# A change to a kernel

A Trainium2 kernel in Tile. Each change is traced through the code before it is run; then its result is given, and at the end why.

## The inputs

The reference program's inputs, by name, type and shape:

~~~text
L0_attn_x: float32 [4, 512, 256]
L0_attn_W_K: float32 [16, 128, 256]
L0_attn_W_Q: float32 [16, 128, 256]
L0_attn_W_V: float32 [16, 128, 256]
L0_attn_W_O: float32 [256, 2048]
L0_ffn_down_w: float32 [256, 128]
L0_ffn_down_b: float32 [128]
L0_ffn_up_w: float32 [128, 256]
L0_ffn_up_b: float32 [256]
L0_ffn_router_w: float32 [256, 8]
L0_ffn_router_b: float32 [8]
L0_ffn_shared_w1: float32 [128, 128]
L0_ffn_shared_b1: float32 [128]
L0_ffn_shared_w2: float32 [128, 128]
L0_ffn_shared_b2: float32 [128]
L0_ffn_core_w: float32 [256, 256]
L0_ffn_core_b: float32 [256]
L0_ffn_e0_w1: float32 [128, 128]
L0_ffn_e0_b1: float32 [128]
L0_ffn_e0_w2: float32 [128, 128]
L0_ffn_e0_b2: float32 [128]
L0_ffn_e1_w1: float32 [128, 256]
L0_ffn_e1_b1: float32 [256]
L0_ffn_e1_w2: float32 [256, 128]
L0_ffn_e1_b2: float32 [128]
L0_ffn_e2_w1: float32 [128, 384]
L0_ffn_e2_b1: float32 [384]
L0_ffn_e2_w2: float32 [384, 128]
L0_ffn_e2_b2: float32 [128]
L0_ffn_e3_w1: float32 [128, 512]
L0_ffn_e3_b1: float32 [512]
L0_ffn_e3_w2: float32 [512, 128]
L0_ffn_e3_b2: float32 [128]
L0_ffn_e4_w1: float32 [128, 128]
L0_ffn_e4_b1: float32 [128]
L0_ffn_e4_w2: float32 [128, 128]
L0_ffn_e4_b2: float32 [128]
L0_ffn_e5_w1: float32 [128, 256]
L0_ffn_e5_b1: float32 [256]
L0_ffn_e5_w2: float32 [256, 128]
L0_ffn_e5_b2: float32 [128]
L0_ffn_e6_w1: float32 [128, 384]
L0_ffn_e6_b1: float32 [384]
L0_ffn_e6_w2: float32 [384, 128]
L0_ffn_e6_b2: float32 [128]
L0_ffn_e7_w1: float32 [128, 512]
L0_ffn_e7_b1: float32 [512]
L0_ffn_e7_w2: float32 [512, 128]
L0_ffn_e7_b2: float32 [128]
L0_c: float32 [4, 256]
L0_wmod: float32 [256, 1536]
~~~

## The kernel

This version passes the check below. Parts that the changes do not touch are left out, as marked.

~~~python
from contextlib import ExitStack
import numpy as np
import concourse.bass as bass
import concourse.tile as tile
from concourse import mybir
from concourse.bass import ts
from concourse.masks import make_causal_mask, make_identity
from concourse._compat import with_exitstack
F32 = mybir.dt.float32
F32R = mybir.dt.float32r
AF = mybir.ActivationFunctionType
ALU = mybir.AluOpType
AX = mybir.AxisListType
PSUM = bass.MemoryType.PSUM
P = 128
B, S, D = 4, 512, 256
H, DH = 16, 128
NT = S // P
DC = D // P
HG = 4
NG = H // HG
L = 128
HID = (128, 256, 384, 512, 128, 256, 384, 512)
E = len(HID)
NCH = sum(HID) // P
COST_LAMBDA = 1e-07
LN_EPS = 1e-05
SCALE = 1.0 / DH**0.5
MASKED = -1e10
BIG = 3e38
ORDER = (3, 2, 0, 6, 4, 5, 1, 7)
WHOLE = (1, 3, 6, 8, 11, 13, 16, 18)
PARTED = tuple(i for i in range(NCH) if i not in WHOLE)
PLACE = tuple(sum(HID[:e]) // P + c for e in ORDER for c in range(HID[e] // P))
def runs(blocks):
    out = []
    for x in blocks:
        if out and x == sum(out[-1]):
            out[-1][1] += 1
        else:
            out.append([x, 1])
    return out
N1, N2 = 0, NCH
UNITS = {
# ... lines 45 to 49 left out
    "whole": ([N2 + PLACE[i] for i in WHOLE], False),
    "shared": ([2 * NCH, 2 * NCH + 1], True),
    "up": ([2 * NCH + 2, 2 * NCH + 3], False),
    "core": (list(range(2 * NCH + 4, 2 * NCH + 8)), True),
    "down": ([2 * NCH + 8, 2 * NCH + 9], True),
}
C_B1, C_B2, C_DOWN = 0, NCH + 1, NCH + 1 + E + 1
C_END = C_DOWN + 1
R_ROUTER, R_COST, R_DESC = 2 * D, 2 * D + E, 2 * D + 2 * E
R_END = R_DESC + E
E_AT = (256, 0, 384, 768)
E_STEP = 384
E_END = 1280
R = 32
NB = P // R
PAIR_AT = (0, 4, 7, 9)
PAIRS = 10
X = PAIRS * R
X_LAST = PAIR_AT[NT - 1] * R
LAST_USE = {f"second{u}": PARTED[4 * u + 3] for u in range(len(PARTED) // 4)}
LAG = 3
FFN_LAG = 3
FFN_OUT = 6
FFN_CORE = (19, 20)
BEFORE3 = 4
EARLY = 2
TO_PART = tuple(u for u, (_, in_parts) in UNITS.items() if in_parts)
PART_AT = (7, 9, 11, 20, 22, 24, 26, 36, 38, 40, 42)
LATE_UNITS = (
    ("first3", "wu", 0),
    ("second2", "aTh", 2),
    ("first4", "wu", 4),
    ("core", "wu", 4),
    ("shared", "T", 5),
    ("up", "vf", 6),
)
@with_exitstack
def adaln_attention_moe_kernel(
    ctx: ExitStack,
    tc: tile.TileContext,
    x: bass.AP,
# ... lines 91 to 100 left out
):
    nc = tc.nc
    const = ctx.enter_context(tc.tile_pool(name="const", bufs=1))
    work = ctx.enter_context(tc.tile_pool(name="work", bufs=2))
    small = ctx.enter_context(tc.tile_pool(name="small", bufs=2))
    psum = ctx.enter_context(tc.tile_pool(name="psum", bufs=2, space=PSUM))
    dram = ctx.enter_context(tc.tile_pool(name="dram", bufs=1, space=bass.MemoryType.DRAM))
    def mm3(o, w, m, start: bool, stop: bool):
        (wh, wl), (mh, ml) = w, m
        nc.tensor.matmul(o, lhsT=wl, rhs=mh, start=start, stop=False)
        nc.tensor.matmul(o, lhsT=wh, rhs=ml, start=False, stop=False)
        nc.tensor.matmul(o, lhsT=wh, rhs=mh, start=False, stop=stop)
    def f32(a: bass.AP) -> bass.AP:
        return a.bitcast(F32)
    def rest(eng, lo, full, hi):
        return eng.tensor_tensor(lo, full, f32(hi), ALU.subtract)
    ctx.enter_context(tc.manual_schedule(engines={mybir.EngineType.PE}))
    xs = []
    for b in range(B):
        xs.append(const.tile([P, NT, D], F32, tag=f"x{b}", name=f"x{b}"))
    def load_x(b: int, pieces: int = 1):
        n = NT // pieces
        for i in range(pieces):
            r0 = b * S + i * n * P
            nc.sync.dma_start(
                xs[b][:, i * n : (i + 1) * n, :],
                x[r0 : r0 + n * P, :].rearrange("(t p) d -> p t d", p=P),
            )
    load_x(0, 2)
    cT = const.tile([P, DC, B], F32, tag="cT", name="cT")
    nc.sync.dma_start(cT, c_t.rearrange("(c p) b -> p c b", p=P))
    wm = {}
    def load_wm(n: int):
        for c in range(DC):
            tag = ("zh", "zl")[c]
            wm[n, c] = work.tile([P, 512], F32, tag=tag, name=f"wmod_{n}_{c}", bufs=3)
            nc.sync.dma_start(wm[n, c], wmod[ts(c, P), ts(n, 512)])
    def load_runs(to: bass.AP, src: list):
        at = 0
        for a in src:
            nc.sync.dma_start(to[:, at : at + a.shape[-1]], a)
            at += a.shape[-1]
    def load_unit(src, nm: str, early: bool = False):
        st = work.tile([P, 512], F32, tag="stage", name=f"st_{nm}")
        nc.sync.dma_start(st, src)
        u = const.tile([P, 2, 512], F32R, tag="wu", name=nm, bufs=10)
        hi, lo = u[:, 0], u[:, 1]
        if early:
            nc.scalar.copy(hi, st)
        else:
            nc.gpsimd.tensor_scalar(hi, st, 1.0, 1.0, ALU.mult, ALU.mult)
        rest(nc.gpsimd, lo, st, hi)
        return hi, lo
    def part(u, at: int, n: int):
        return u[0][:, at : at + n], u[1][:, at : at + n]
# ... lines 156 to 160 left out
    gb1 = const.tile([P, NCH], F32, tag="gb1", name="gb1")
    parts_d: dict[str, bass.AP] = {}
    wf_t: dict[str, bass.AP] = {}
    def wf_runs(u: str):
        return [wf[:, at * P : (at + n) * P] for at, n in runs(UNITS[u][0])]
    staged: dict[str, bass.AP] = {}
    def stage_wf(u: str):
        n = len(UNITS[u][0]) * P
        staged[u] = work.tile([P, 512], F32, tag="stage", name=f"st_wf_{u}")[:, :n]
        load_runs(staged[u], wf_runs(u))
    def part_wf(u: str):
        n = len(UNITS[u][0]) * P
        st = staged[u]
        d = parts_d[u] = dram.tile([P, 3, n], F32, tag=f"wfp_{u}", name=f"wfp_{u}")
        if u.startswith("second"):
            nc.sync.dma_start(d[:, 2, :], st)
        hi = work.tile([P, 512], F32R, tag="stage", name=f"hi_wf_{u}")[:, :n]
        nc.scalar.copy(hi, st)
        nc.sync.dma_start(d[:, 0, :], f32(hi))
        rest(nc.gpsimd, st.bitcast(F32R), st, hi)
        nc.sync.dma_start(d[:, 1, :], st)
    def load_wf(u: str, tag: str = "wu"):
        blocks, in_parts = UNITS[u]
        n = len(blocks) * P
        pool, bufs = (const, 10) if tag == "wu" else (work, 3 if tag == "vf" else 2)
        if not in_parts:
            wf_u[u] = pool.tile([P, n], F32, tag=tag, name=f"wf_{u}", bufs=bufs)
            load_runs(wf_u[u], wf_runs(u))
            return
        t = wf_t[u] = pool.tile([P, 2, 512], F32, tag=tag, name=f"wf_{u}", bufs=bufs)
        wf_u[u] = t[:, 0, :n].bitcast(F32R), t[:, 1, :n].bitcast(F32R)
        if u.startswith("second"):
            nc.sync.dma_start(t[:, 1, :n], parts_d[u][:, 2, :])
        else:
            load_parts(u)
    def load_parts(u: str):
        n = len(UNITS[u][0]) * P
        nc.sync.dma_start(wf_t[u][:, :, :n], parts_d[u][:, :2, :])
    sc_e = small.tile([P, DC, B], F32, bufs=1, tag="silu_e", name="sc_e")
# ... lines 200 to 202 left out
    sc = small.tile([P, DC, B], F32, bufs=1, tag="silu", name="sc")
    nc.vector.tensor_mul(sc, cT, sc_e)
    ct = const.tile([P, C_END], F32, tag="cols", name="cols")
# ... lines 206 to 217 left out
    rt = const.tile([P, R_END - R_ROUTER], F32, tag="rows", name="rows")
    nc.sync.dma_start(rt, rows[R_ROUTER:].partition_broadcast(P))
    router_w = const.tile([P, DC, 2 * E], F32, tag="router", name="router")
    nc.vector.memset(router_w, 0.0)
    nc.sync.dma_start(router_w[:, :, :E], router.rearrange("p (c n) -> p c n", n=E))
    minus_half = const.tile([P, NT], F32, tag="minus_half", name="minus_half")
    nc.gpsimd.memset(minus_half, -0.5)
    ident = const.tile([P, P], F32, tag="ident", name="ident")
    make_identity(nc, ident)
    mask = const.tile([P, NT, P], F32, tag="mask", name="mask")
# ... lines 228 to 230 left out
    def mod_w(c: int, f: int, n: int) -> bass.AP:
        return wm[f // 512, c][:, f % 512 : f % 512 + n]
    modT = const.tile([P, 8, B], F32, tag="modT", name="modT")
    def modulation(which: int):
        pt = psum.tile([P, 4, B], F32, tag="pj", name=f"pt_mod_{which}", bufs=3)
# ... lines 236 to 247 left out
    gates_d = dram.tile([B, 2, D], F32, tag="gates", name="gates_d")
    def make_gates():
        pm = psum.tile([B, 2, D], F32, tag="pj", name="pm", bufs=3)
# ... lines 251 to 259 left out
        g = work.tile([B, 2, D], F32, tag="kh", name="g_raw")
        nc.scalar.copy(g, pm)
        sgn = work.tile([B, 2, D], F32, tag="kl", name="g_sgn")
        nc.vector.tensor_scalar(sgn, g, 0.0, 2.0, ALU.is_ge, ALU.mult)
        mag = work.tile([B, 2, D], F32, tag="tmp", name="g_mag")
        nc.vector.tensor_scalar(mag, g, -1.0, None, ALU.mult)
        nc.vector.scalar_tensor_tensor(mag, mag, 0.25, g, op0=ALU.max, op1=ALU.max)
        gates = work.tile([B, 2, D], F32, tag="tmp", name="gates")
        nc.vector.scalar_tensor_tensor(gates, sgn, 1.0, mag, op0=ALU.subtract, op1=ALU.mult)
        nc.sync.dma_start(gates_d, gates)
    def gate_rows(b: int, which: int):
        t = const.tile([P, D], F32, tag=f"gate{b}", name=f"gate_{b}_{which}")
        nc.sync.dma_start(t, gates_d[b, which].partition_broadcast(P))
        return t
    def normed(b: int, which: int):
        st = small.tile([P, NT, 6], F32, tag="st", name=f"st_{b}_{which}")
        mv = small.tile([P, NT, 2], F32, tag="mv", name=f"mv_{b}_{which}")
        for t in range(NT):
            nc.vector.bn_stats(st[:, t, :], xs[b][:, t, :])
        for t in range(NT):
            nc.vector.bn_aggr(mv[:, t, :], st[:, t, :])
        rstd = small.tile([P, NT], F32, tag="rstd", name=f"rstd_{b}_{which}")
        nc.gpsimd.tensor_scalar(rstd, mv[:, :, 1], LN_EPS, 1.0, ALU.add, ALU.mult)
        nc.gpsimd.tensor_tensor(rstd, rstd, minus_half, ALU.pow)
        xn = work.tile([P, DC, NT, P], F32, tag="xn", name=f"xn_{b}_{which}", bufs=1)
        for t in range(NT):
            nc.vector.tensor_scalar(
                xn[:, :, t, :],
                xs[b][:, t, :].rearrange("p (c d) -> p c d", c=DC),
                mv[:, t, 0:1],
                rstd[:, t : t + 1],
                ALU.subtract,
                ALU.mult,
            )
        return xn
    recent: dict[str, mybir.Instruction] = {}
    xns: dict[tuple[int, int], bass.AP] = {}
    hT: dict[int, tuple] = {}
    h2T: dict[int, tuple] = {}
    def modulated(b: int, which: int):
        xn = xns[b, which]
        hi = const.tile([P, DC, S], F32R, tag=f"hTh{b}", name=f"hTh_{b}_{which}")
        lo = const.tile([P, DC, S], F32R, tag=f"hTl{b}", name=f"hTl_{b}_{which}")
        (h2T if which else hT)[b] = hi, lo
        first = not (b or which)
        whole = []
        for c in range(DC):
            ptr = psum.tile([P, S], F32, tag="pj", name=f"ptn_{b}_{which}_{c}", bufs=3)
            for t in range(NT):
                nc.tensor.transpose(ptr[:, ts(t, P)], xn[:, c, t, :], ident)
            scale = modT[:, 4 * which + 2 + c, b : b + 1]
            shift = modT[:, 4 * which + c, b : b + 1]
            if c and not first:
                nc.scalar.activation(ptr, ptr, AF.Identity, bias=shift, scale=scale)
            else:
                nc.vector.tensor_scalar(ptr, ptr, scale, shift, ALU.mult, ALU.add)
            whole.append(ptr)
            for d in (c,) if not first else range(DC) if c == DC - 1 else ():
                nc.scalar.copy(hi[:, d, :], whole[d])
                recent["norm"] = rest(nc.vector, lo[:, d, :], whole[d], hi[:, d, :]).ins
            yield
    gate_a: dict[int, bass.AP] = {}
    vs: dict[tuple[int, int], tuple] = {}
    def norm_batch(b: int, which: int):
        if which and b > 1:
            with tc.issue_after(recent["hidden"]):
                xns[b, which] = normed(b, which)
            return
        xns[b, which] = normed(b, which)
    def gate_attention(b: int):
        gate_a[b] = gate_rows(b, 0)
    def values(b: int, pr: int, u: int):
        hh, hl = hT[b]
        if u == 0:
            vs[b, pr] = (
                work.tile([P, NT - 1, 2 * DH], F32R, tag="vh", name=f"vh_{b}_{pr}", bufs=3),
                work.tile([P, NT - 1, 2 * DH], F32R, tag="vl", name=f"vl_{b}_{pr}", bufs=3),
                work.tile([P, 2 * DH], F32, tag="vf", name=f"vf_{b}_{pr}", bufs=3),
            )
        vh, vl, vf = vs[b, pr]
        pv = psum.tile([P, 2, 2 * DH], F32, tag="pj", name=f"pv_{b}_{pr}_{u}", bufs=3)
        for t in range(2):
            tok = ts(2 * u + t, P)
            for c in range(DC):
                mm3(
                    pv[:, t, :],
                    (hh[:, c, tok], hl[:, c, tok]),
                    part(wv_u[pr], c * 2 * DH, 2 * DH),
                    c == 0,
                    c == DC - 1,
                )
        n = 2 if u == 0 else 1
        s = slice(2 * u, 2 * u + n)
        nc.scalar.copy(vh[:, s, :], pv[:, :n, :])
        rest(nc.vector, vl[:, s, :], pv[:, :n, :], vh[:, s, :])
        if u:
            nc.scalar.copy(vf, pv[:, 1, :])
    def project(b: int, h: int, w: int):
        hh, hl = hT[b]
        nm = "qk"[w]
        pp = psum.tile([P, S], F32, tag="pj", name=f"p{nm}_{b}_{h}", bufs=3)
# ... lines 361 to 369 left out
        first = work.tile([P, P], F32, tag=f"{nm}f", name=f"{nm}f_{b}_{h}")
        hi = work.tile([P, S - f], F32R, tag=f"{nm}h", name=f"{nm}h_{b}_{h}")
        lo = work.tile([P, S - f], F32R, tag=f"{nm}l", name=f"{nm}l_{b}_{h}")
# ... lines 373 to 376 left out
    def weights(b: int, h: int, q, k):
        e = work.tile([P, E_END], F32, tag="e", name=f"e_{b}_{h}")
        nm = small.tile([P, NT], F32, tag="nmax", name=f"nmax_{b}_{h}", bufs=4)
        tot = small.tile([P, NT], F32, tag="tot", name=f"tot_{b}_{h}", bufs=4)
        inv = small.tile([P, NT], F32, tag="inv", name=f"inv_{b}_{h}", bufs=4)
        for t in range(NT):
            n = (t + 1) * P
            ps = psum.tile([P, S], F32, tag="sc", name=f"ps_{b}_{h}_{t}")
# ... lines 385 to 407 left out
    def turned(b: int, h: int, e):
        tb = work.tile([P, NB, X], F32, tag="T", name=f"T_{b}_{h}")
# ... lines 410 to 420 left out
        moved = dram.tile([NB, R, NB, X], F32, tag="moved", name=f"moved_{b}_{h}")
# ... lines 422 to 425 left out
        aT = work.tile([P, NB, X], F32, tag="aT", name=f"aT_{b}_{h}", bufs=3)
        nc.sync.dma_start(aT, moved.rearrange("i s a x -> (i s) a x"))
        return aT
    def parted(b: int, h: int, aT):
        hi = work.tile([P, NB, X_LAST], F32R, tag="aTh", name=f"aTh_{b}_{h}")
        full = aT[:, :, :X_LAST]
        nc.scalar.copy(hi, full)
        lo = full.bitcast(F32R)
        rest(nc.gpsimd, lo, full, hi)
        return hi, lo, aT[:, :, X_LAST:]
    def mixed(b: int, h: int, aT):
        hi, lo, last = aT
        vh, vl, vf = vs[b, h // 2]
        d = ts(h % 2, DH)
        pz = psum.tile([P, NB, NT, R], F32, tag="av", name=f"pz_{b}_{h}", bufs=1)
        for c in range(NT - 1):
            s = slice(PAIR_AT[c] * R, PAIR_AT[c + 1] * R)
            mm3(pz[:, :, c:, :], (vh[:, c, d], vl[:, c, d]), (hi[:, :, s], lo[:, :, s]), c == 0, False)
        nc.tensor.matmul(pz[:, :, NT - 1, :], lhsT=vf[:, d], rhs=last, start=False, stop=True)
        zh = work.tile([P, S], F32R, tag="zh", name=f"zh_{b}_{h}", bufs=3)
        zl = work.tile([P, S], F32R, tag="zl", name=f"zl_{b}_{h}", bufs=3)
        by_block = "p (t a r) -> p a t r"
        recent["z"] = nc.scalar.copy(zh.rearrange(by_block, a=NB, r=R), pz).ins
        rest(
            nc.vector,
            zl.rearrange(by_block, a=NB, r=R),
            pz,
            zh.rearrange(by_block, a=NB, r=R),
        )
        return zh, zl
    def pair(a: bass.AP) -> bass.AP:
        return a.unsqueeze(1).to_broadcast([P, 2, a.shape[-1]])
    outs: dict[tuple[int, int], list] = {}
    def project_out(b: int, h: int, z):
        g, j = h // HG, h % HG
        if j == 0:
            outs[b, g] = [
                psum.tile([P, 2, D], F32, tag=f"po{u}", name=f"po_{b}_{g}_{u}", bufs=1)
                for u in range(NT // 2)
            ]
        for u, po in enumerate(outs[b, g]):
            for t in range(2):
                tok = ts(2 * u + t, P)
                mm3(
                    po[:, t, :],
                    (z[0][:, tok], z[1][:, tok]),
                    part(wo_u[h // 2], (h % 2) * D, D),
                    j == 0 and t == 0,
                    j == HG - 1 and t == 1,
                )
            if j == HG - 1:
                tmp = work.tile([P, 2, D], F32, tag="tmp", name=f"tmp_{b}_{g}_{u}")
                nc.vector.tensor_tensor(tmp, po, pair(gate_a[b]), ALU.mult)
                xu = xs[b][:, 2 * u : 2 * u + 2, :]
                nc.gpsimd.tensor_tensor(xu, xu, tmp, ALU.add)
    routed: dict[int, bass.AP] = {}
    last_exps: dict[str, mybir.Instruction] = {}
    def route(b: int):
        n = S // R
        def each(a: bass.AP) -> bass.AP:
            return a.unsqueeze(2).to_broadcast([R, n, E])
        def row(a: bass.AP) -> bass.AP:
            return a.unsqueeze(1).to_broadcast([R, n, E])
        def t2(nm):
            return small.tile([P, n], F32, tag=f"r_{nm}", name=f"r_{nm}_{b}", bufs=1)[:R]
        pl = psum.tile([P, S], F32, tag="pj", name=f"pl_{b}", bufs=3)[:R]
        parts = [(c, a) for c in range(DC) for a in h2T[b]]
        for i, (c, a) in enumerate(parts):
            nc.tensor.matmul(
                pl, lhsT=rw[:, c], rhs=a[:, c, :], start=i == 0, stop=i == len(parts) - 1
            )
        lt = work.tile([P, S], F32, tag="stage", name=f"lt_{b}")[:R]
        nc.vector.transpose(lt, pl)
        lt3 = lt.rearrange("p (j e) -> p j e", e=R)
        lg = small.tile([P, n * E], F32, tag="r_lg", name=f"r_lg_{b}", bufs=1)[:R]
        lg = lg.rearrange("p (j e) -> p j e", e=E)
        nc.vector.tensor_tensor(lg, lt3[:, :, :E], lt3[:, :, E : 2 * E], ALU.add)
        ex, s, hot1, gt = (
            lt[:, i * n * E : (i + 1) * n * E].rearrange("p (j e) -> p j e", e=E) for i in range(4)
        )
        nc.vector.tensor_tensor(lg, lg, row(rbias[:R]), ALU.add)
        m, sm, f, g1, g2 = (t2(nm) for nm in ("m", "sm", "f", "g1", "g2"))
        desc = rt[:R, R_DESC - R_ROUTER : R_DESC - R_ROUTER + E]
        def top(hot):
            nc.vector.tensor_reduce(m, lg, AX.X, ALU.max)
            nc.vector.tensor_tensor(lg, lg, each(m), ALU.subtract)
            nc.vector.scalar_tensor_tensor(s, lg, 0.0, row(desc), op0=ALU.is_ge, op1=ALU.mult)
            nc.vector.tensor_reduce(f, s, AX.X, ALU.max)
            nc.vector.tensor_tensor(hot, s, each(f), ALU.is_equal)
        def exp(to, a, spare):
            if b == 0:
                last_exps["route"] = nc.scalar.activation(to, a, AF.Exp).ins
                return
            nc.scalar.activation(to, a, AF.Tanh, scale=0.5)
            nc.vector.tensor_scalar(spare, to, -1.0, 1.0, ALU.mult, ALU.add)
            nc.vector.reciprocal(spare, spare)
            nc.vector.scalar_tensor_tensor(to, to, 1.0, spare, op0=ALU.add, op1=ALU.mult)
        top(hot1)
        exp(ex, lg, gt)
        nc.vector.tensor_reduce(sm, ex, AX.X, ALU.add)
        nc.vector.reciprocal(sm, sm)
        nc.vector.scalar_tensor_tensor(lg, hot1, -BIG, lg, op0=ALU.mult, op1=ALU.add)
        top(gt)
        exp(g1, m, g2)
        nc.vector.scalar_tensor_tensor(g1, g1, 1.0, sm, op0=ALU.subtract, op1=ALU.mult)
        nc.scalar.activation(g1, g1, AF.Tanh, scale=-0.5)
        nc.vector.tensor_scalar(g2, g1, -0.5, 0.5, ALU.mult, ALU.add)
        nc.vector.tensor_scalar(g1, g1, 0.5, 0.5, ALU.mult, ALU.add)
        nc.vector.tensor_tensor(hot1, hot1, each(g1), ALU.mult)
        nc.vector.tensor_tensor(gt, gt, each(g2), ALU.mult)
        ge = s.rearrange("p j e -> p (j e)")
        nc.vector.tensor_tensor(
            ge.rearrange("p (e j) -> p j e", e=E), hot1, gt, ALU.add
        )
        turned_gt = ex.rearrange("p j e -> p (j e)")
        nc.vector.transpose(turned_gt, ge)
        gates_e = dram.tile([E, S], F32, tag=f"gates_e{b}", name=f"gates_e_{b}")
# ... lines 543 to 547 left out
    def w1(i: int):
        return part(wf_u[f"first{i // 4}"], (i % 4) * P, P) if i < NCH else part(
            wf_u["shared"], 0, P
        )
    def w2(i: int, b: int):
        if i == NCH:
            return part(wf_u["shared"], P, P)
        if i in WHOLE:
            return wf_u["whole"][:, ts(WHOLE.index(i), P)]
        k = PARTED.index(i)
        if b == 0:
            return wf_t[f"second{k // 4}"][:, 1, ts(k % 4, P)]
        return part(wf_u[f"second{k // 4}"], (k % 4) * P, P)
    idle = const.tile([P, E], F32, tag="idle", name="idle")
    cvec = const.tile([P, 1], F32, tag="cvec", name="cvec")
    def idle_output(e: int, mine: list[int]):
        pc = psum.tile([P, 1], F32, tag="pj", name=f"pc_{e}", bufs=3)
        for n, i in enumerate(mine):
            at = PLACE[i]
            nc.tensor.matmul(
                pc, lhsT=w2(i, 0), rhs=gb1[:, at : at + 1], start=n == 0, stop=n == len(mine) - 1
            )
        nc.vector.tensor_copy(idle[:, e : e + 1], pc)
    def constant():
        b2s = small.tile([P, 2], F32, tag="b2s", name="b2s", bufs=1)
        nc.vector.tensor_reduce(b2s[:, :1], ct[:, C_B2 : C_B2 + E], AX.X, ALU.add)
        nc.vector.scalar_tensor_tensor(
            b2s[:, :1], ct[:, C_B2 + E : C_B2 + E + 1], 0.1, b2s[:, :1], op0=ALU.mult, op1=ALU.add
        )
        nc.vector.tensor_reduce(b2s[:, 1:], idle, AX.X, ALU.add)
        nc.vector.tensor_tensor(cvec, b2s[:, :1], b2s[:, 1:], ALU.add)
    def output_bias():
        out_b = work.tile([P, 2, D], F32, tag="tmp", name="out_b")
        nc.sync.dma_start(
            out_b.rearrange("p k d -> p (k d)"), rows[:R_ROUTER].partition_broadcast(P)
        )
        obias = const.tile([P, D], F32, tag="mask", name="obias")
        nc.gpsimd.tensor_tensor(obias, out_b[:, 0, :], out_b[:, 1, :], ALU.add)
        return obias
    begun: dict[int, mybir.Instruction] = {}
    def before_chunks(b: int):
        hh, hl = h2T[b]
        pd = psum.tile([P, S], F32, tag="pj", name=f"pd_{b}", bufs=3)
        for c in range(DC):
            mm3(pd, part(wf_u["down"], c * L, L), (hh[:, c, :], hl[:, c, :]), c == 0, c == DC - 1)
        with ExitStack() as after:
            for i in last_exps.values() if b == 0 else ():
                after.enter_context(tc.issue_after(i))
            nc.scalar.activation(pd, pd, AF.Gelu, bias=ct[:, C_DOWN : C_DOWN + 1])
        ghh = work.tile([P, S], F32R, tag="vh", name=f"ghh_{b}", bufs=3)
        ghl = work.tile([P, S], F32R, tag="vl", name=f"ghl_{b}", bufs=3)
        nc.vector.tensor_copy(ghh, pd)
        begun[b] = rest(nc.vector, ghl, pd, ghh).ins
        return ghh, ghl
    prepared: dict[int, tuple] = {}
    HALVES = (slice(0, S // 2), slice(S // 2, S))
    class Mixture:
        def __init__(self, b: int):
            self.b = b
            self.hidden_in = prepared[b]
            self.oacc = work.tile([P, S], F32, tag="kh", name=f"oacc_{b}")
            self.gx = [
                work.tile([P, DC, S], F32R, tag="aT", name=f"gx{k}_{b}", bufs=3) for k in "hl"
# ... lines 611 to 624 left out
        def first(self, k: int, at: int):
            b = self.b
            e, c, n = self.order[k]
            if e < E and c == 0:
                self.spreads[e] = work.tile(
                    [P, S], F32, tag="spread", name=f"spread_{b}_{e}", bufs=2
                )
                nc.sync.dma_start(self.spreads[e], routed[b][e].partition_broadcast(P))
            third = b and at % 3 == 2
            ph = psum.tile(
                [P, S], F32, tag="av" if third else "sc", name=f"ph_{b}_{k}", bufs=1 if third else 2
            )
            mm3(ph, w1(k), self.hidden_in, True, True)
            bias = b1[:, NCH:] if e == E else b1[:, PLACE[k] : PLACE[k] + 1]
            if k in WHOLE or (not b and k < NCH):
                tag = "aTh" if b and WHOLE.index(k) % 3 == 2 else "qh"
                if not b:
                    tag = ("qh", "e")[k % 2]
                hid = work.tile([P, S], F32, tag=tag, name=f"hid_{b}_{k}")
                recent["hidden"] = nc.scalar.activation(
                    hid, ph, AF.Gelu, bias=bias
                ).ins
                return k, hid
            hid = work.tile([P, S], F32, tag="e", name=f"hid_{b}_{k}")
            nc.scalar.activation(hid, ph, AF.Gelu, bias=bias)
            self.parted += 1
            tag = "v" if self.parted % 4 == 3 else "z"
            ah = work.tile([P, S], F32R, tag=f"{tag}h", name=f"ah_{b}_{k}", bufs=3)
            al = work.tile([P, S], F32R, tag=f"{tag}l", name=f"al_{b}_{k}", bufs=3)
            if e == E:
                nc.scalar.activation(ah, hid, AF.Copy, scale=0.1)
                nc.vector.scalar_tensor_tensor(
                    al, hid, 0.1, f32(ah), op0=ALU.mult, op1=ALU.subtract
                )
            else:
                recent["hidden"] = nc.scalar.copy(ah, hid).ins
                recent["parted"] = rest(nc.vector, al, hid, ah).ins
            return k, (ah, al)
        def second(self, k: int, act, s: slice = slice(0, S)):
            b = self.b
            e, c, n = self.order[k]
            if c == 0:
                mine = (b or self.place[e] > 3) and s.start == 0
                self.accs[e, s.start] = psum.tile(
                    [P, s.stop - s.start],
                    F32,
                    tag=f"po{self.place[e] % 2}" if mine else "pj",
                    name=f"acc_{b}_{e}_{s.start}",
                    bufs=1 if mine else 3,
                )
            acc = self.accs[e, s.start]
            if k in WHOLE or (not b and k < NCH):
                nc.tensor.matmul(acc, lhsT=w2(k, b), rhs=act[:, s], start=c == 0, stop=c == n - 1)
            else:
                mm3(acc, w2(k, b), [a[:, s] for a in act], c == 0, c == n - 1)
            if c == n - 1:
                if b == 0 and e < E:
                    idle_output(e, list(range(k - n + 1, k + 1)))
                    for u in [u for u, at in LAST_USE.items() if k - n < at <= k]:
                        load_parts(u)
                self.expert(e, s)
        def expert(self, e: int, s: slice):
            b, acc, oacc = self.b, self.accs[e, s.start], self.oacc
            if e == E:
                if s.start == 0:
                    self.oF = work.tile([P, S], F32, tag="kl", name=f"oF_{b}")
                nc.vector.scalar_tensor_tensor(
                    self.oF[:, s], acc, cvec, oacc[:, s], op0=ALU.add, op1=ALU.add
                )
                return
            to = oacc
            if e != self.start:
                to = work.tile([P, S], F32, tag="kl", name=f"part_{b}_{e}")
            nc.vector.scalar_tensor_tensor(
                to, acc, idle[:, e : e + 1], self.spreads[e], op0=ALU.subtract, op1=ALU.mult
            )
            if e != self.start:
                recent["added"] = nc.gpsimd.tensor_tensor(oacc, oacc, to, ALU.add).ins
        def gelu_inputs(self):
            hh, hl = h2T[self.b]
            gxh, gxl = self.gx
            hF = work.tile([P, DC, S], F32, tag="T", name=f"h2F_{self.b}")
            for c in range(DC):
                nc.gpsimd.tensor_tensor(hF[:, c, :], f32(hh[:, c, :]), f32(hl[:, c, :]), ALU.add)
                nc.scalar.activation(hF[:, c, :], hF[:, c, :], AF.Gelu)
                nc.gpsimd.tensor_scalar(gxh[:, c, :], hF[:, c, :], 1.0, 1.0, ALU.mult, ALU.mult)
                rest(nc.gpsimd, gxl[:, c, :], hF[:, c, :], gxh[:, c, :])
        def gate_bias(self, obias):
            b = self.b
            self.gate = gate_rows(b, 1)
            gbias = work.tile([P, D], F32, tag="vf", name=f"gbias_{b}", bufs=3)
            nc.gpsimd.tensor_tensor(gbias, obias, self.gate, ALU.mult)
            for u in range(NT // 2):
                xu = xs[b][:, 2 * u : 2 * u + 2, :]
                nc.gpsimd.tensor_tensor(xu, xu, pair(gbias), ALU.add)
        def core(self, u: int):
            py = psum.tile([P, 2, D], F32, tag="pj", name=f"py_{self.b}_{u}", bufs=3)
            self.pys.append(py)
            gxh, gxl = self.gx
            for t in range(2):
                tok = ts(2 * u + t, P)
                for c in range(DC):
                    mm3(
                        py[:, t, :],
                        (gxh[:, c, tok], gxl[:, c, tok]),
                        part(wf_u["core"], c * D, D),
                        c == 0 and t == 0,
                        False,
                    )
        def outputs(self, us=range(NT // 2)):
            b = self.b
            for u in us:
                py = self.pys[u]
                y = work.tile([P, 2, D], F32, tag="tmp", name=f"y_{b}_{u}")
                xu = xs[b][:, 2 * u : 2 * u + 2, :]
                r0 = b * S + 2 * u * P
                for t in range(2):
                    tok = ts(2 * u + t, P)
                    nc.tensor.matmul(
                        py[:, t, :], lhsT=self.oF[:, tok], rhs=wf_u["up"], start=False, stop=t == 1
                    )
                if b < B - 1:
                    nc.vector.tensor_tensor(y, py, pair(self.gate), ALU.mult)
                    nc.gpsimd.tensor_tensor(y, y, xu, ALU.add)
                    nc.sync.dma_start(
                        out[r0 : r0 + 2 * P, :].rearrange("(t p) d -> p t d", p=P), y
                    )
                else:
                    for t in range(2):
                        nc.vector.tensor_tensor(y[:, t, :], py[:, t, :], self.gate, ALU.mult)
                        eng = nc.vector if u else nc.gpsimd
                        eng.tensor_tensor(y[:, t, :], y[:, t, :], xu[:, t, :], ALU.add)
                        nc.sync.dma_start(out[r0 + t * P : r0 + (t + 1) * P, :], y[:, t, :])
    def all_ffn():
        going = []
        at = 0
        before = None
        for b in range(B):
            m = Mixture(b)
            for k in range(NCH + 1):
                begun = m.first(k, at)
                if len(going) == FFN_LAG:
                    mm, done_k, act = going.pop(0)
                    halves = mm.b == B - 1 and mm.order[done_k][0] == mm.last
                    for s in HALVES if halves else (slice(0, S),):
                        mm.second(done_k, act, s)
                going.append((m, *begun))
                at += 1
                if k == FFN_OUT and before:
                    before.outputs()
                if k == 10:
                    with tc.issue_after(recent["added"]):
                        m.gelu_inputs()
                if at == NCH + FFN_LAG:
                    constant()
                if b == 0 and k == 12:
                    obias = output_bias()
                if k == (3 if b else 14):
                    with tc.issue_after(recent["added"]):
                        m.gate_bias(obias)
                if b + 1 < B:
                    if k == 16:
                        prepared[b + 1] = before_chunks(b + 1)
                    if k in FFN_CORE:
                        m.core(len(m.pys))
                yield
            before = m
        m.core(0)
        *others, (_, *args) = going
        for _, *a in others:
            m.second(*a)
        m.core(1)
        for s in HALVES:
            m.second(*args, s)
        m.outputs()
        yield
    with tc.manual_schedule(engines={mybir.EngineType.DVE, mybir.EngineType.Activation}):
        norm_batch(0, 0)
    modulation(0)
    with tc.manual_schedule(engines={mybir.EngineType.DVE, mybir.EngineType.Activation}):
        for _ in modulated(0, 0):
            pass
    order = [
        (b, h) for g in range(NG) for b in range(B) for h in range(g * HG, (g + 1) * HG)
    ]
    N = len(order)
    waiting = []
    done = []
    begun_norms = []
    def modulate(b: int, which: int):
        m = modulated(b, which)
        next(m)
        begun_norms.append(m)
    def end_norm():
        for m in begun_norms:
            next(m)
        begun_norms.clear()
    def finish(n: int, b: int, h: int, z):
        project_out(b, h, z)
        if h == H - 1:
            later.setdefault(n + 1, []).append((norm_batch, b, 1))
            later.setdefault(n + 3 + (b > 1) + (BEFORE3 - 1) * (b > 2), []).append((modulate, b, 1))
            later.setdefault(n + 4 + (b > 1) + (BEFORE3 - 1) * (b > 2), []).append((route, b))
    def part_one(k: int):
        b, h, aT = waiting[k]
        waiting[k] = b, h, parted(b, h, aT)
    b, h = order[0]
    q, k = project(b, h, 0), project(b, h, 1)
    values(b, h // 2, 0)
    ctx.enter_context(tc.issue_after(recent["norm"]))
    rw = const.tile([P, DC, R], F32R, tag="rw", name="rw")
    nc.vector.tensor_copy(rw[:, :, :E], router_w[:, :, :E])
    rest(nc.vector, rw[:, :, E : 2 * E], router_w[:, :, :E], rw[:, :, :E])
    nc.vector.tensor_copy(rw[:, :, 2 * E : 3 * E], router_w[:, :, E:])
    nc.vector.tensor_copy(rw[:, :, 3 * E :], router_w[:, :, E:])
    rbias = const.tile([P, E], F32, tag="rbias", name="rbias")
    nc.vector.tensor_tensor(rbias, rt[:, :E], rt[:, E : 2 * E], ALU.subtract)
    later[1] = [(make_gates,)]
    for b in range(B):
        later[2 + b] = [(gate_attention, b)]
    later[2 + B] = [(modulation, 1)]
    for n, (b, h) in enumerate(order):
        scores = weights(b, h, q, k)
        nb, nh = order[n + 1] if n + 1 < N else (None, None)
        next(scores)
        _, least, *_ = next(scores)
# ... lines 851 to 875 left out
        e, _, exp, by_sum = next(scores)
        if len(waiting) > 1:
            part_one(-2)
        if h % 2 == 0:
# ... lines 880 to 885 left out
        if done:
            finish(n, *done.pop())
        if len(waiting) == LAG:
            db, dh, aT = waiting.pop(0)
            done.append((db, dh, mixed(db, dh, aT)))
        with ExitStack() as after:
            if nb is None:
                after.enter_context(tc.issue_after(begun[0]))
            waiting.append((b, h, turned(b, h, e)))
        with tc.issue_after(by_sum):
            if b == B - 1 and h + HG < H:
                wqk_u[h + HG] = load_unit(wqk[h + HG], f"wqk{h + HG}")
                if h % 2 == 0:
                    wv_u[(h + HG) // 2] = load_unit(wv[(h + HG) // 2], f"wv{(h + HG) // 2}")
            if b == 0 and h >= HG and h % 2 == 0:
                wo_u[h // 2] = load_unit(wo[h // 2], f"wo{h // 2}")
            if b == B - 1 and h + HG >= H:
                for u in (
                    ("down", "first0"),
                    ("whole", "second0"),
                    ("first1",),
                    ("first2", "second1"),
                )[h + HG - H]:
                    load_wf(u)
    steps = all_ffn()
    for _ in range(EARLY):
        next(steps)
    with tc.issue_after(recent["z"]):
        part_one(-2)
    n = N
    going = True
    while going:
        for f, *args in later.pop(n, ()):
            f(*args)
        if done:
            finish(n, *done.pop())
        end_norm()
        if waiting:
            db, dh, aT = waiting.pop(0)
            done.append((db, dh, mixed(db, dh, aT)))
        if n == N:
            with tc.issue_after(recent["z"]):
                part_one(-1)
        for u, tag, at in LATE_UNITS:
            if at == n - N:
                with tc.issue_after(by_sum):
                    load_wf(u, tag)
        for _ in range(2 if n - N <= LAG else 3):
            going = next(steps, True) is None
        n += 1
def kernel(**inputs):
    import concourse.bacc as _bacc
    from concourse.bass_utils import run_bass_kernel_spmd as _run
    a = {k.removeprefix("L0_"): np.asarray(v) for k, v in inputs.items()}
    def chunked(w):
        return w.reshape(-1, P, w.shape[1]).transpose(1, 0, 2).reshape(P, -1)
    def heads(w):
        return w.reshape(H, DH, DC, P).transpose(0, 3, 2, 1)
# ... lines 944 to 988 left out
    arrays, args = {}, []
    for name, v in packed.items():
        v = np.ascontiguousarray(v)
        arrays[f"in_{name}"] = v
        args.append(
            nc.dram_tensor(
# ... lines 995 to 997 left out
    args.append(nc.dram_tensor("out_0", (B * S, D), F32, kind="ExternalOutput").ap())
# ... lines 999 to 1003 left out
~~~

## The check

Each version is built for the chip and then run in the instruction-level simulator with its race detector on. The run must end, and the outputs must be finite and agree with the reference within bounds. A version can fail by a data race, a semaphore race, a deadlock, NaN or inf, wrong values, a read of memory that it has not written, or a refusal by the build. The simulator fills memory that was never written with NaN and refuses most reads of bytes that still belong to an earlier tile. Tile gives a tile its slot at its first write; tiles of one tag take their slots in the order in which the code first writes them, while other ready work may be reordered; a deadlock over slots is found when the kernel is built. The race detector takes semaphore waits and drains, with what follows from them, as order. Queue order serves between TensorE's matmuls and transposes, except in the row-tile case below; on another engine it does not order a compute instruction's write after an earlier compute instruction's read, whatever the distance. It also counts as data races, when nothing orders them, two engines on one PSUM bank and 32-partition quadrant, reads included; two matmuls from different row tiles of one tiling mode into one bank and quadrant; and two Pool instructions in which different Q7 cores both read or both write the same 16 partitions, the cores being counted from each operand's start partition. A wait on an engine's compute instruction covers its earlier compute instructions. Most reads of SBUF or PSUM bytes last written under another tensor's name are refused, padding included.

## Change 1, to the kernel above

~~~diff
--- before.py
+++ after.py
@@ -70,7 +70,7 @@
 LAG = 3
 FFN_LAG = 3
 FFN_OUT = 6
-FFN_CORE = (19, 20)
+FFN_CORE = (4, 5)
 BEFORE3 = 4
 EARLY = 2
 TO_PART = tuple(u for u, (_, in_parts) in UNITS.items() if in_parts)
@@ -276,12 +276,16 @@
         mv = small.tile([P, NT, 2], F32, tag="mv", name=f"mv_{b}_{which}")
         for t in range(NT):
             nc.vector.bn_stats(st[:, t, :], xs[b][:, t, :])
+            if t % 2:
+                yield
         for t in range(NT):
             nc.vector.bn_aggr(mv[:, t, :], st[:, t, :])
         rstd = small.tile([P, NT], F32, tag="rstd", name=f"rstd_{b}_{which}")
         nc.gpsimd.tensor_scalar(rstd, mv[:, :, 1], LN_EPS, 1.0, ALU.add, ALU.mult)
         nc.gpsimd.tensor_tensor(rstd, rstd, minus_half, ALU.pow)
-        xn = work.tile([P, DC, NT, P], F32, tag="xn", name=f"xn_{b}_{which}", bufs=1)
+        for _ in range(3):
+            yield
+        xn = xns[b, which] = work.tile([P, DC, NT, P], F32, tag="xn", name=f"xn_{b}_{which}", bufs=1)
         for t in range(NT):
             nc.vector.tensor_scalar(
                 xn[:, :, t, :],
@@ -291,7 +295,8 @@
                 ALU.subtract,
                 ALU.mult,
             )
-        return xn
+            if t % 2:
+                yield
     recent: dict[str, mybir.Instruction] = {}
     xns: dict[tuple[int, int], bass.AP] = {}
     hT: dict[int, tuple] = {}
@@ -303,29 +308,44 @@
         (h2T if which else hT)[b] = hi, lo
         first = not (b or which)
         whole = []
-        for c in range(DC):
+        def turn(c: int):
             ptr = psum.tile([P, S], F32, tag="pj", name=f"ptn_{b}_{which}_{c}", bufs=3)
             for t in range(NT):
                 nc.tensor.transpose(ptr[:, ts(t, P)], xn[:, c, t, :], ident)
+            whole.append(ptr)
+        def scaled(c: int):
+            ptr = whole[c]
             scale = modT[:, 4 * which + 2 + c, b : b + 1]
             shift = modT[:, 4 * which + c, b : b + 1]
             if c and not first:
                 nc.scalar.activation(ptr, ptr, AF.Identity, bias=shift, scale=scale)
             else:
                 nc.vector.tensor_scalar(ptr, ptr, scale, shift, ALU.mult, ALU.add)
-            whole.append(ptr)
+        def parts(c: int):
+            nc.scalar.copy(hi[:, c, :], whole[c])
+            recent["norm"] = rest(nc.vector, lo[:, c, :], whole[c], hi[:, c, :]).ins
+        if which and b:
+            for c in range(DC):
+                turn(c)
+                yield
+                scaled(c)
+                yield
+                parts(c)
+            yield
+            return
+        for c in range(DC):
+            turn(c)
+            scaled(c)
             for d in (c,) if not first else range(DC) if c == DC - 1 else ():
-                nc.scalar.copy(hi[:, d, :], whole[d])
-                recent["norm"] = rest(nc.vector, lo[:, d, :], whole[d], hi[:, d, :]).ins
+                parts(d)
             yield
     gate_a: dict[int, bass.AP] = {}
     vs: dict[tuple[int, int], tuple] = {}
+    def all_of(f, *args):
+        for _ in f(*args):
+            pass
     def norm_batch(b: int, which: int):
-        if which and b > 1:
-            with tc.issue_after(recent["hidden"]):
-                xns[b, which] = normed(b, which)
-            return
-        xns[b, which] = normed(b, which)
+        all_of(normed, b, which)
     def gate_attention(b: int):
         gate_a[b] = gate_rows(b, 0)
     def values(b: int, pr: int, u: int):
@@ -494,9 +514,11 @@
             nc.tensor.matmul(
                 pl, lhsT=rw[:, c], rhs=a[:, c, :], start=i == 0, stop=i == len(parts) - 1
             )
+        yield
         lt = work.tile([P, S], F32, tag="stage", name=f"lt_{b}")[:R]
         nc.vector.transpose(lt, pl)
         lt3 = lt.rearrange("p (j e) -> p j e", e=R)
+        yield
         lg = small.tile([P, n * E], F32, tag="r_lg", name=f"r_lg_{b}", bufs=1)[:R]
         lg = lg.rearrange("p (j e) -> p j e", e=E)
         nc.vector.tensor_tensor(lg, lt3[:, :, :E], lt3[:, :, E : 2 * E], ALU.add)
@@ -504,11 +526,13 @@
             lt[:, i * n * E : (i + 1) * n * E].rearrange("p (j e) -> p j e", e=E) for i in range(4)
         )
         nc.vector.tensor_tensor(lg, lg, row(rbias[:R]), ALU.add)
+        yield
         m, sm, f, g1, g2 = (t2(nm) for nm in ("m", "sm", "f", "g1", "g2"))
         desc = rt[:R, R_DESC - R_ROUTER : R_DESC - R_ROUTER + E]
         def top(hot):
             nc.vector.tensor_reduce(m, lg, AX.X, ALU.max)
             nc.vector.tensor_tensor(lg, lg, each(m), ALU.subtract)
+            yield
             nc.vector.scalar_tensor_tensor(s, lg, 0.0, row(desc), op0=ALU.is_ge, op1=ALU.mult)
             nc.vector.tensor_reduce(f, s, AX.X, ALU.max)
             nc.vector.tensor_tensor(hot, s, each(f), ALU.is_equal)
@@ -517,22 +541,30 @@
                 last_exps["route"] = nc.scalar.activation(to, a, AF.Exp).ins
                 return
             nc.scalar.activation(to, a, AF.Tanh, scale=0.5)
+            yield
             nc.vector.tensor_scalar(spare, to, -1.0, 1.0, ALU.mult, ALU.add)
             nc.vector.reciprocal(spare, spare)
             nc.vector.scalar_tensor_tensor(to, to, 1.0, spare, op0=ALU.add, op1=ALU.mult)
-        top(hot1)
-        exp(ex, lg, gt)
+        yield from top(hot1)
+        yield
+        yield from exp(ex, lg, gt)
+        yield
         nc.vector.tensor_reduce(sm, ex, AX.X, ALU.add)
         nc.vector.reciprocal(sm, sm)
         nc.vector.scalar_tensor_tensor(lg, hot1, -BIG, lg, op0=ALU.mult, op1=ALU.add)
-        top(gt)
-        exp(g1, m, g2)
+        yield
+        yield from top(gt)
+        yield
+        yield from exp(g1, m, g2)
         nc.vector.scalar_tensor_tensor(g1, g1, 1.0, sm, op0=ALU.subtract, op1=ALU.mult)
+        yield
         nc.scalar.activation(g1, g1, AF.Tanh, scale=-0.5)
+        yield
         nc.vector.tensor_scalar(g2, g1, -0.5, 0.5, ALU.mult, ALU.add)
         nc.vector.tensor_scalar(g1, g1, 0.5, 0.5, ALU.mult, ALU.add)
         nc.vector.tensor_tensor(hot1, hot1, each(g1), ALU.mult)
         nc.vector.tensor_tensor(gt, gt, each(g2), ALU.mult)
+        yield
         ge = s.rearrange("p j e -> p (j e)")
         nc.vector.tensor_tensor(
             ge.rearrange("p (e j) -> p j e", e=E), hot1, gt, ALU.add
@@ -585,6 +617,12 @@
         nc.gpsimd.tensor_tensor(obias, out_b[:, 0, :], out_b[:, 1, :], ALU.add)
         return obias
     begun: dict[int, mybir.Instruction] = {}
+    beside: list = []
+    def next_piece():
+        while beside:
+            if next(beside[0], True) is None:
+                return
+            beside.pop(0)
     def before_chunks(b: int):
         hh, hl = h2T[b]
         pd = psum.tile([P, S], F32, tag="pj", name=f"pd_{b}", bufs=3)
@@ -641,12 +679,15 @@
                 if not b:
                     tag = ("qh", "e")[k % 2]
                 hid = work.tile([P, S], F32, tag=tag, name=f"hid_{b}_{k}")
-                recent["hidden"] = nc.scalar.activation(
-                    hid, ph, AF.Gelu, bias=bias
-                ).ins
+                nc.scalar.activation(hid, ph, AF.Gelu, bias=bias)
                 return k, hid
             hid = work.tile([P, S], F32, tag="e", name=f"hid_{b}_{k}")
             nc.scalar.activation(hid, ph, AF.Gelu, bias=bias)
+            return k, hid
+        def parts(self, k: int, hid):
+            b, e = self.b, self.order[k][0]
+            if k in WHOLE or (not b and k < NCH):
+                return k, hid
             self.parted += 1
             tag = "v" if self.parted % 4 == 3 else "z"
             ah = work.tile([P, S], F32R, tag=f"{tag}h", name=f"ah_{b}_{k}", bufs=3)
@@ -657,8 +698,8 @@
                     al, hid, 0.1, f32(ah), op0=ALU.mult, op1=ALU.subtract
                 )
             else:
-                recent["hidden"] = nc.scalar.copy(ah, hid).ins
-                recent["parted"] = rest(nc.vector, al, hid, ah).ins
+                nc.scalar.copy(ah, hid)
+                rest(nc.vector, al, hid, ah)
             return k, (ah, al)
         def second(self, k: int, act, s: slice = slice(0, S)):
             b = self.b
@@ -702,13 +743,17 @@
                 recent["added"] = nc.gpsimd.tensor_tensor(oacc, oacc, to, ALU.add).ins
         def gelu_inputs(self):
             hh, hl = h2T[self.b]
+            self.hF = work.tile([P, DC, S], F32, tag="T", name=f"h2F_{self.b}")
+            for c in range(DC):
+                nc.gpsimd.tensor_tensor(
+                    self.hF[:, c, :], f32(hh[:, c, :]), f32(hl[:, c, :]), ALU.add
+                )
+        def gelu_parts(self, c: int):
             gxh, gxl = self.gx
-            hF = work.tile([P, DC, S], F32, tag="T", name=f"h2F_{self.b}")
-            for c in range(DC):
-                nc.gpsimd.tensor_tensor(hF[:, c, :], f32(hh[:, c, :]), f32(hl[:, c, :]), ALU.add)
-                nc.scalar.activation(hF[:, c, :], hF[:, c, :], AF.Gelu)
-                nc.gpsimd.tensor_scalar(gxh[:, c, :], hF[:, c, :], 1.0, 1.0, ALU.mult, ALU.mult)
-                rest(nc.gpsimd, gxl[:, c, :], hF[:, c, :], gxh[:, c, :])
+            hF = self.hF[:, c, :]
+            nc.scalar.activation(hF, hF, AF.Gelu)
+            nc.gpsimd.tensor_scalar(gxh[:, c, :], hF, 1.0, 1.0, ALU.mult, ALU.mult)
+            rest(nc.gpsimd, gxl[:, c, :], hF, gxh[:, c, :])
         def gate_bias(self, obias):
             b = self.b
             self.gate = gate_rows(b, 1)
@@ -768,13 +813,19 @@
                     halves = mm.b == B - 1 and mm.order[done_k][0] == mm.last
                     for s in HALVES if halves else (slice(0, S),):
                         mm.second(done_k, act, s)
-                going.append((m, *begun))
+                going.append((m, *m.parts(*begun)))
+                for _ in range(2 if k in WHOLE or not b else 1):
+                    next_piece()
                 at += 1
+                if before and k in FFN_CORE:
+                    before.core(len(before.pys))
                 if k == FFN_OUT and before:
                     before.outputs()
-                if k == 10:
+                if k == 9:
                     with tc.issue_after(recent["added"]):
                         m.gelu_inputs()
+                if k in (11, 12):
+                    m.gelu_parts(k - 11)
                 if at == NCH + FFN_LAG:
                     constant()
                 if b == 0 and k == 12:
@@ -785,8 +836,6 @@
                 if b + 1 < B:
                     if k == 16:
                         prepared[b + 1] = before_chunks(b + 1)
-                    if k in FFN_CORE:
-                        m.core(len(m.pys))
                 yield
             before = m
         m.core(0)
@@ -821,10 +870,17 @@
         begun_norms.clear()
     def finish(n: int, b: int, h: int, z):
         project_out(b, h, z)
-        if h == H - 1:
+        if h < H - 1:
+            return
+        if b < 2:
             later.setdefault(n + 1, []).append((norm_batch, b, 1))
-            later.setdefault(n + 3 + (b > 1) + (BEFORE3 - 1) * (b > 2), []).append((modulate, b, 1))
-            later.setdefault(n + 4 + (b > 1) + (BEFORE3 - 1) * (b > 2), []).append((route, b))
+        if b == 0:
+            later.setdefault(n + 3, []).append((modulate, b, 1))
+            later.setdefault(n + 4, []).append((all_of, route, b))
+        else:
+            if b > 1:
+                beside.append(normed(b, 1))
+            beside.extend((modulated(b, 1), route(b)))
     def part_one(k: int):
         b, h, aT = waiting[k]
         waiting[k] = b, h, parted(b, h, aT)
@@ -907,6 +963,9 @@
                     ("first2", "second1"),
                 )[h + HG - H]:
                     load_wf(u)
+    ctx.enter_context(
+        tc.manual_schedule(engines={mybir.EngineType.DVE, mybir.EngineType.Activation})
+    )
     steps = all_ffn()
     for _ in range(EARLY):
         next(steps)
@@ -920,12 +979,12 @@
         if done:
             finish(n, *done.pop())
         end_norm()
+        if n == N + 1:
+            with tc.issue_after(recent["z"]):
+                part_one(-1)
         if waiting:
             db, dh, aT = waiting.pop(0)
             done.append((db, dh, mixed(db, dh, aT)))
-        if n == N:
-            with tc.issue_after(recent["z"]):
-                part_one(-1)
         for u, tag, at in LATE_UNITS:
             if at == n - N:
                 with tc.issue_after(by_sum):
~~~

### Trace

1. Hunks in order.
   - `FFN_CORE` (19, 20) becomes (4, 5).
   - `normed` becomes a generator and writes `xns[b, which]` itself (tags st, mv, rstd, xn).
   - `modulated` gets a slow path for `which and b` (PSUM tag pj, hTh/hTl).
   - `norm_batch` drains `normed` through `all_of`, without `issue_after`.
   - `route`, `top` and `exp` become generators (pj, stage, r_*).
   - `beside` and `next_piece` are new.
   - `first` is split into `first` and `parts` (e, zh/zl, vh/vl); `recent["hidden"]` and `recent["parted"]` go.
   - `gelu_inputs` is split (T, aT) and runs at k = 9, 11, 12.
   - `core` moves to the next batch.
   - `finish` feeds `beside`.
   - DVE and Activation become manually scheduled from `all_ffn` on.
   - `part_one(-1)` moves from n = N to N + 1, before `mixed`.

2. When does each batch reach `beside`? N = 64. Item n is mixed at n + 3 and finished at n + 4. The h = 15 items are n = 51, 55, 59, 63. So b = 0 finishes at 55, b = 1 at 59, b = 2 at 63 and b = 3 at N + 3. Batch 1 gets `norm_batch` at 60, before the EARLY steps after n = 63, so `xn = xns[b, which]` in `modulated(1, 1)` finds its key. Batch 2's key is set in `normed(2, 1)`, which stands in front of `modulated(2, 1)` in the list, and generator bodies start only at their first `next`. No KeyError arises.

3. Pieces per generator. `modulated` has 5 yields: turn0; scaled0; parts0 with turn1; scaled1; parts1. `route` for b > 0 has 14: three before `top`, then 1 + 1 + 1 + 1 + 1 to the first `-BIG` line, then 1 + 1 + 1 + 1 + 1 + 1 to the two `hot1`/`gt` products; its tail runs in the next call. `normed` has 2 + 3 + 2 = 7. `next(beside[0], True) is None` returns after a yield; an ended generator yields True and is popped, and the loop starts the next one. Positions:
   - modulated(1) 1–5, route(1) 6–19, tail at 20
   - normed(2) 20–26, modulated(2) 27–31, route(2) 32–45, tail at 46
   - normed(3) 46–52, modulated(3) 53–57, route(3) 58–71, tail at 72

4. Are these early enough? Batch 0 makes 2 × 21 = 42 calls. Batch 1 makes 21 + 8 = 29, reaching 71. Batch 2, k = 0 makes the 72nd.
   - `before_chunks(1)` at b = 0, k = 16 needs pieces 1–5, done by k = 2.
   - `before_chunks(2)` at b = 1, k = 16 needs piece 31, done in batch 0.
   - `before_chunks(3)` at b = 2, k = 16 needs piece 57, done at b = 1, k = 10.
   - The gates are read by `routed[b][e]` from k = 0 of b. Route(1) ends at b = 0, k = 9, route(2) at b = 1, k = 2, route(3) at b = 2, k = 0. All come before.
   - The steps run 2 EARLY, then 2 per n, so finish(63) at N + 3 precedes k = 8, about piece 17; normed(3) is in the list long before 46.

   The lines of `route` that store the gates are left out, but they stand in its tail.

5. Can in-order PE, DVE and ACT deadlock over pj (3 slots)? In batch 0 an acc (place ≤ 3, chunks 0–10) is live in k = 3–6, 7–9, 10, 11–13; `idle_output` adds a pc, copied at once; pieces hold one ptr or pl. That makes at most three, each read before a fourth is written. At k = 13 second(10) finishes the last pj acc before piece 27 takes a ptr. Pl of piece 32 (k = 15) is read by piece 33 at k = 16, before pd. In batch 1, py0 at k = 4 and py1 at k = 5 stay live until `outputs` at k = 6. Calls there: k0 43; k1 44, 45; k2 46; k3 47, 48; k4 49; k5 50; k6 51, 52. All of 46–52 are `normed`, with no PSUM. Turn0 is piece 53 at k = 7, after `outputs`. So there is room. Later batches have no pj pieces.

6. `core` after its own batch: does gx survive? Tag aT has 3 slots. gx of b is written at k = 11, 12; `before.core` reads it at k = 4, 5 of b + 1; the next gx is written at k = 11. In batch 0 the slots come from aT_61 and aT_62, mixed at N and N + 1, and k = 11 lies in N + 4. gx_1 takes aT_63's slot and one of gx_0's, already read. `self.gx` and `pys` belong to `before`, whose object is kept. For b = 3 the tail still calls `m.core(0)` and `m.core(1)`. The count `len(before.pys)` gives 0 then 1.

7. `recent["added"]` at k = 9: is it set? ORDER gives e = 3 chunks 0–3 and e = 2 chunks 4–6. At k = 9 the list holds 6, 7, 8 and pops 6, the last chunk of e = 2. `expert` then reaches `recent["added"] = ...`, if `self.start` is ORDER's first (`__init__` is partly left out; the place test agrees with it). This precedes `if k == 9` in the step. It is set exactly in time.

8. Tag T, 2 slots: `h2F_0` is now first written at k = 9 (N + 3), "shared" at N + 5, the same order as before; T_62 and T_63 end with their move to DRAM. `self.hF` is read at k = 11 and 12 in the same batch, so h2F_1 can follow in its slot. Its bytes come from `gelu_inputs`, both c, before the Gelu.

9. `parts` after `second`: a hid in tag e (2 slots) that `parts` splits is written in `first(k)` and read in the same step. At b = 0, k = 20 the slots hold hid17 and hid19. Gelu of hid20 on ACT needs second(17), which is issued after first(20) on PE. Does PE wait for ACT there? second(17) reads hid17 only, so PE goes on and frees the slot; no cycle. At b = 1, k = 0 the slot of hid20 is free after its parts. ah/al are now written after second(k − 3), which only eases tags z and v. The tuple `m.parts(*begun)` returns (k, hid) or (k, (ah, al)), as `second` expects.

10. `part_one(-1)` at N + 1: `waiting` is [62, 63], so −1 is 63; hi_63 takes the aTh slot of hi_61, released by mixed(61) at N. `mixed` of 62 follows, then 63 at N + 2, already parted. "second2" in aTh is loaded at N + 2, after hi_63, into hi_62's slot. An ACT wait on aT_63 is only a stall: that DMA needs nothing later on ACT.

11. Single-slot tags: xn_2 is written at piece 25, after modulated(1) turned c = 1 (piece 3); xn_3 at 51, after piece 29. Each r_* tile of the next route follows the previous route's tail. `lt` in stage lives across pieces; no other writer of stage is printed after n = 63. gate_bias changes xs[b] at k = 14 or 3 of b, after `normed(b, 1)` has read it.

12. Operand legality: no new operand kinds. Activation in place on PSUM, DVE reading PSUM, Pool on SBUF only (`hF`, gx, `rstd`) fit the PSUM page of the Trainium skill, which bars Pool from PSUM. ACT copy and DVE subtract on one ptr bank are separate accesses which Tile's dependencies serialise per bank. Dropped `recent` keys have no printed reader left.

13. Weighing: nothing found fails. The riskiest new access is pj shared by pieces with py at k = 4–6, closed by pieces 46–52 being `normed`; next is `recent["added"]` at k = 9, closed by second(6). What remains is the unseen parts of `__init__`, `route` and the behaviour of a manual schedule entered midway. The forecast is a pass.

Verdict before the run: it passes the check (chance of passing: 85 in 100).

### Result

The version passed the check. It also gave the right result on a Trainium2 chip.

## Why change 1 passed

A near version deadlocked:

~~~text
DeadlockException: Deadlock detected!
Tile ptn_3_1_1_9096 (needed by I-9097, InstMatmult from kernel.py::314) is waiting for a slot of tag 'pj' of pool 'psum' (bufs=3); all of that tag's slots are held by ptn_3_1_0_9090, py_0_0_9039, py_0_1_9067.
Tile spread_1_6_9132 (needed by I-9133, InstDMACopy from kernel.py::673) is waiting for a slot of tag 'spread' of pool 'work' (bufs=2); all of that tag's slots are held by spread_1_0_9113, spread_1_2_9023.
If the tiles on a line above must be live at the same time, raise bufs= for their tag or give some of them another tag.
  line 1061, in kernel: with tile.TileContext(nc, schedule_with_timeline_sim=True) as tc:
~~~

From that version to this one:

~~~diff
--- before.py
+++ after.py
@@ -326,13 +326,10 @@
             recent["norm"] = rest(nc.vector, lo[:, c, :], whole[c], hi[:, c, :]).ins
         if which and b:
-            turn(0)
-            yield
-            scaled(0)
-            turn(1)
-            yield
-            parts(0)
-            scaled(1)
-            yield
-            parts(1)
+            for c in range(DC):
+                turn(c)
+                yield
+                scaled(c)
+                yield
+                parts(c)
             yield
             return
~~~

The tightest place is PSUM tag "pj", with 3 slots. `before.core(len(before.pys))` runs at k = 4 and 5, and both py tiles stay live until `before.outputs()` at k = 6. Pieces also take "pj" slots, and PE, DVE and Activation all run in written order.

In batch 1, calls 46 to 52 fall in k = 2 to 6 (two at k = 6, which is in `WHOLE`), and all seven are `normed(3, 1)`, which uses no PSUM. `turn(0)` of batch 3 is piece 53, at k = 7, after `outputs`. The loop also runs `parts(c)` before the next `turn(c)`, so only one ptn tile is live at a time; with both py tiles that would still be three.

The near version had four yields, not five, in each `modulated`. The two that run before batch 3's, for batches 1 and 2, pull it forward by two calls: turn 0 is call 51 and turn 1 call 52, both at k = 6 before `outputs`, and `turn(1)` came before `parts(0)`. The message agrees: `ptn_3_1_1` waits while `ptn_3_1_0`, `py_0_0` and `py_0_1` hold all slots. PE stands at turn 1, ahead of the "up" matmuls that finish the py tiles; the subtract of `parts(0)`, the last read of the first ptn tile, is queued on DVE behind their readers. The spread line is likely a consequence.

The deciding rule, three slots with fixed queue order, comes from the code and the message.

The trace in hindsight. The forecast was right. Step 5 decided it: it counted pieces 46 to 52 as `normed`, put turn 0 at piece 53 and k = 7, and so placed it after `outputs`. Step 3's five yields, and the 14 and 7 of the others, carry that count; the near run's names fit the same count with four yields. Step 5 did not use the second margin, that `parts(0)` precedes `turn(1)`, so that one ptr tile beside two py tiles would still fit.

Steps 4, 7 and 8 rested partly on left-out lines of `route`, `__init__` and `turned`, and step 13 left the manual schedule open. The pass in the simulator settles those doubts for the check; the right result on the chip is reported separately.

To carry over. When generator pieces are interleaved with steps under manual engine order, count the yields to place each PSUM write, then count the live tiles of its tag against bufs before the step that releases them. A piece that takes a second tile before it frees its first is the one to place with care.
